# A change to a kernel

A Trainium2 kernel in Tile for eight cores. Each change is traced through the code before it is run; then its result is given, and at the end why.

## The inputs

From the reference program:

~~~python
kernel_name = 'mk_prb_d2_jaxref_r4_8b3d3a'
~~~

The reference program's inputs, by name, type and shape, before any split over the cores:

~~~text
L0_attn_x: bfloat16 [8, 1024, 256]
L0_attn_Wq: bfloat16 [256, 256]
L0_attn_Wk: bfloat16 [256, 256]
L0_attn_Wv: bfloat16 [256, 256]
L0_attn_Wo: bfloat16 [256, 256]
L0_ffn_W_gate: bfloat16 [256, 8]
L0_ffn_b_gate: bfloat16 [8]
L0_ffn_W1: bfloat16 [8, 256, 256]
L0_ffn_b1: bfloat16 [8, 256]
L0_ffn_W2: bfloat16 [8, 256, 256]
L0_ffn_b2: bfloat16 [8, 256]
L1_attn_Wq: bfloat16 [256, 256]
L1_attn_Wk: bfloat16 [256, 256]
L1_attn_Wv: bfloat16 [256, 256]
L1_attn_Wo: bfloat16 [256, 256]
L1_attn_bo: bfloat16 [256]
L1_ffn_We: bfloat16 [8, 256, 256]
L1_ffn_be: bfloat16 [8, 256]
L1_ffn_Wg: bfloat16 [256, 8]
L1_ffn_bg: bfloat16 [8]
~~~

## The kernel

This version passes the check below.

~~~python
from concourse import mybir, bass
AF = mybir.ActivationFunctionType
ALU = mybir.AluOpType
bf = mybir.dt.bfloat16
f32 = mybir.dt.float32
u32 = mybir.dt.uint32
NO_SYNC = mybir.DependencyInfo(mybir.DependencyClass.NoSync, mybir.DependencyReason.DATA)
def input_shard_spec():
    return {"L0_attn_x": (("core_a", "core_b", "hbm"), None, None)}
class K:
    def __init__(self, tc, ins, out):
        self.tc, self.nc, self.ins, self.out = tc, tc.nc, ins, out
    def consts(self):
        nc, cp = self.nc, self.cp
        ident = self.ident = cp.tile([128, 128], bf, name="ident")
        nc.gpsimd.memset(ident[:], 1.0)
        nc.gpsimd.affine_select(ident[:], ident[:], pattern=[[-1, 128]], compare_op=ALU.is_equal, fill=0.0, base=0, channel_multiplier=1)
        par = cp.tile([128, 4], f32, name="par")
        self.even = cp.tile([128, 1], f32, name="even")
        self.odd = cp.tile([128, 1], f32, name="odd")
        nc.gpsimd.memset(par[:], 1.0)
        nc.gpsimd.affine_select(par[:], par[:], pattern=[[-32, 4]], compare_op=ALU.is_ge, fill=0.0, base=0, channel_multiplier=1)
        nc.gpsimd.affine_select(par[:], par[:], pattern=[[32, 4]], compare_op=ALU.is_ge, fill=0.0, base=15, channel_multiplier=-1)
        nc.vector.reduce_sum(self.even[:], par[:], axis=mybir.AxisListType.X)
        nc.vector.tensor_scalar(self.odd[:], self.even[:], -1.0, 1.0, op0=ALU.mult, op1=ALU.add)
        self.mhalf = cp.tile([128, 4], f32, name="mhalf")
        nc.gpsimd.memset(self.mhalf[:], -0.5)
        self.iota = cp.tile([128, 8], f32, name="iota")
        self.V = []
        for l in range(2):
            v = cp.tile([128, 8, 16, 17], bf, name=f"V{l}")
            self.V.append(v)
        nc.gpsimd.memset(self.V[0][:, :, :, 16:17], 1.0)
        self.wpad = []
        for l in range(2):
            w = cp.tile([128, 4, 128], bf, name=f"wpad{l}")
            self.wpad.append(w)
    def load(self):
        nc, cp, ins = self.nc, self.cp, self.ins
        self.x = []
        xv = ins["L0_attn_x"][0].rearrange("(i p) d -> p i d", p=128)
        for g in range(2):
            self.x.append(cp.tile([128, 4, 256], bf, name=f"x{g}"))
        stage = self.stp.tile([128, 32, 256], bf, name="stage")
        self.raw = {}
        def attn_w(l, i, n, eng):
            t = stage[:, 8 * l + 2 * i:8 * l + 2 * i + 2, :]
            eng.dma_start(out=t, in_=ins[f"L{l}_attn_{n}"][:, :].rearrange("(a p) m -> p a m", p=128))
            self.raw[n, l] = t
        nc.sync.dma_start(out=self.x[0][:, 0:2, :], in_=xv[:, 0:2, :])
        nc.scalar.dma_start(out=self.x[0][:, 2:4, :], in_=xv[:, 2:4, :])
        attn_w(0, 0, "Wq", nc.sync)
        attn_w(0, 1, "Wk", nc.scalar)
        attn_w(0, 2, "Wv", nc.sync)
        nc.scalar.dma_start(out=self.x[1][:], in_=xv[:, 4:8, :])
        self.Wg, self.bg = [], []
        self.brow = []
        for l in range(2):
            self.Wg.append(cp.tile([128, 2, 8], bf, name=f"Wg{l}"))
            self.bg.append(cp.tile([128, 8], bf, name=f"bg{l}"))
            self.brow.append(cp.tile([128, 256], bf, name=f"brow{l}"))
        self.b1 = cp.tile([128, 8, 2], bf, name="b1")
        self.b2 = cp.tile([8, 256], bf, name="b2")
        self.W1 = cp.tile([128, 8, 2, 256], bf, name="W1")
        self.W2 = cp.tile([128, 8, 2, 256], bf, name="W2")
        self.We = cp.tile([128, 8, 2, 256], bf, name="We")
        self.bpad = stage[:, 16:24, :].rearrange("p e (a c) -> p e a c", c=128)
        def gate_w(l, wn, bn):
            nc.sync.dma_start(out=self.Wg[l][:], in_=ins[wn][:, :].rearrange("(a p) e -> p a e", p=128))
            nc.sync.dma_start(out=self.bg[l][:], in_=ins[bn][:].partition_broadcast(128))
        def big(t, n):
            v = ins[n][:, :, :].rearrange("e (a p) h -> p e a h", p=128)
            for q in range(4):
                nc.sync.dma_start(out=t[:, 2 * q:2 * q + 2], in_=v[:, 2 * q:2 * q + 2])
        gate_w(0, "L0_ffn_W_gate", "L0_ffn_b_gate")
        big(self.W1, "L0_ffn_W1")
        nc.sync.dma_start(out=self.b1[:], in_=ins["L0_ffn_b1"][:, :].rearrange("e (a p) -> p e a", p=128))
        nc.sync.dma_start(out=self.b2[:], in_=ins["L0_ffn_b2"][:, :])
        attn_w(0, 3, "Wo", nc.sync)
        big(self.W2, "L0_ffn_W2")
        for i, n in enumerate(("Wq", "Wk", "Wv", "Wo")):
            attn_w(1, i, n, nc.sync)
        gate_w(1, "L1_ffn_Wg", "L1_ffn_bg")
        big(self.We, "L1_ffn_We")
    def late_consts(self):
        nc = self.nc
        for l in range(2):
            nc.gpsimd.memset(self.wpad[l][:], 0.0)
            nc.gpsimd.memset(self.wpad[l][:, :, 8:9], 1.0)
            nc.gpsimd.memset(self.brow[l][:], 0.0)
        nc.sync.dma_start(out=self.brow[1][0:8, :], in_=self.ins["L1_ffn_be"][:, :])
        nc.sync.dma_start(out=self.brow[1][8:9, :], in_=self.ins["L1_attn_bo"][:].unsqueeze(0))
        for e in range(8):
            nc.gpsimd.memset(self.iota[:, e:e + 1], float(e))
        nc.gpsimd.memset(self.V[1][:, :, :, 16:17], 1.0)
        nc.gpsimd.memset(self.bpad, 0.0)
        for e in range(8):
            nc.gpsimd.tensor_copy(self.bpad[:, e, :, e:e + 1], self.b1[:, e, :].unsqueeze(2))
        yield 0.0
    def gtile(self, shape, dt, name):
        return self.gp.tile(shape, dt, name=name, tag="g")
    def transpose_weights(self, l, names, evac):
        nc = self.nc
        for n in names:
            raw = self.raw[n, l]
            ps = self.gtile([128, 2, 256], bf, "wT_ps")
            for mb in range(2):
                for nb in range(2):
                    nc.tensor.transpose(ps[:, mb, nb * 128:(nb + 1) * 128], raw[:, nb, mb * 128:(mb + 1) * 128], self.ident[:])
            t = self.cp.tile([128, 2, 256], bf, name=f"{n}T{l}")
            evac(t[:], ps[:])
            self.WT[n, l] = t
            yield 0.4
    def bias_prep(self):
        nc = self.nc
        while self.slot < 8:
            yield None
        bp = self.bpad
        self.nb1 = self.cp.tile([128, 8, 2], f32, name="nb1")
        nc.vector.tensor_scalar(self.nb1[:], self.b1[:], -1.0, None, op0=ALU.mult)
        ps = self.gtile([128, 256], f32, "b2ps")
        for e in range(8):
            for hb in range(2):
                nc.tensor.matmul(ps[:], bp[:, e, hb, :], self.W2[:, e, hb, :], start=(e + hb == 0), stop=(e == 7 and hb == 1))
        nc.vector.tensor_tensor(self.brow[0][0:8, :], ps[0:8, :], self.b2[:], op=ALU.add)
        yield 0.9
    def ln_proj(self, l, h):
        nc = self.nc
        g, o = h // 2, 2 * (h % 2)
        first = l == 0 and h == 0
        while l == 1 and h not in self.fdone:
            yield None
        src = self.x[g] if l == 0 else self.r[0, g]
        st = self.sp.tile([128, 2, 6], f32, name="st")
        mv = self.sp.tile([128, 2, 2], f32, name="mv")
        ve = self.sp.tile([128, 2], f32, name="ve")
        rs = self.sp.tile([128, 2], f32, name="rs")
        xn = self.wp.tile([128, 2, 256], bf, name="xn")
        for i in range(2):
            nc.vector.bn_stats(st[:, i, :], src[:, o + i, :])
            nc.vector.bn_aggr(mv[:, i, :], st[:, i, :])
        nc.vector.tensor_scalar(ve[:], mv[:, :, 1], 1e-5, None, op0=ALU.add)
        nc.gpsimd.tensor_tensor(rs[:], ve[:], self.mhalf[:, 0:2], op=ALU.pow)
        for i in range(2):
            nc.vector.tensor_scalar(xn[:, i, :], src[:, o + i, :], mv[:, i, 0:1], rs[:, i:i + 1], op0=ALU.subtract, op1=ALU.mult)
        yield 0.1
        yield from self.after(2)
        ps = self.gtile([128, 2, 256], bf, "xT_ps")
        for i in range(2):
            for c in range(2):
                nc.tensor.transpose(ps[:, c, i * 128:(i + 1) * 128], xn[:, i, c * 128:(c + 1) * 128], self.ident[:])
        if h % 2 == 0:
            self.xT[l, g] = self.xp.tile([128, 2, 512], bf, name="xT")
        xT = self.xT[l, g][:, :, o * 128:(o + 2) * 128]
        nc.vector.tensor_copy(xT, ps[:])
        yield 0.3
        yield from self.after(1)
        for f in range(2):
            fs = slice(f * 128, (f + 1) * 128)
            pqk = self.gtile([128, 2, 256], f32, "pqk")
            for j, n in enumerate(("Wq", "Wk")):
                for mb in range(2):
                    nc.tensor.matmul(pqk[:, j, :], self.WT[n, l][:, mb, fs], xT[:, mb, :], start=(mb == 0), stop=(mb == 1))
            q = self.qp.tile([128, 2, 256], bf, name="q")
            k = self.kp.tile([128, 256], bf, name="k")
            nc.vector.tensor_scalar(q[:, 0, :], pqk[:, 0, :], self.even[:], None, op0=ALU.mult)
            if first:
                nc.scalar.activation(q[:, 1, :], pqk[:, 0, :], AF.Copy, scale=self.odd[:])
            else:
                nc.vector.tensor_scalar(q[:, 1, :], pqk[:, 0, :], self.odd[:], None, op0=ALU.mult)
            nc.vector.tensor_copy(k[:], pqk[:, 1, :])
            self.Q[l, h, f], self.Kt[l, h, f] = q, k
            yield 0.53
        pv = self.gtile([128, 2, 256], f32, "pv")
        for j in range(2):
            for mb in range(2):
                nc.tensor.matmul(pv[:, j, :], xT[:, mb, j * 128:(j + 1) * 128], self.WT["Wv", l][:, mb, :], start=(mb == 0), stop=(mb == 1))
        nc.vector.tensor_copy(self.V[l][:, 2 * h:2 * h + 2, :, 0:16], pv[:].rearrange("p j (h d) -> p j h d", d=16))
        self.Vdone.add((l, h))
        yield 0.53
    def scores(self, slot):
        nc = self.nc
        l, h, f, kb = slot
        q0 = 128 if kb == 2 * h + 1 else 0
        S = [self.Sp.tile([128, 2, 512], f32, name="S")[:, :, 0:2 * (256 - q0)] for _ in range(2)]
        K, Q = self.Kt[l, kb // 2, f], self.Q[l, h, f]
        for r in (2, 3, 0, 1):
            rr = slice(32 * r, 32 * r + 32)
            nc.tensor.matmul(S[r // 2][:, r % 2, :], K[rr, (kb % 2) * 128:(kb % 2 + 1) * 128], Q[rr, :, q0:256],
                             start=True, stop=True, tile_position=(32 * r, 0))
        return S
    def exps(self, slot, S):
        nc = self.nc
        l, h, f, kb = slot
        w = 128 if kb == 2 * h + 1 else 256
        P = []
        for s in range(2):
            p = self.pp.tile([128, 2, 2, w], bf, name="P", tag="P")
            nc.scalar.activation(p[:].rearrange("p r a q -> p r (a q)"), S[s], AF.Exp, scale=0.25)
            if kb >= 2 * h:
                ap = p[:, :, :, 0:128]
                nc.gpsimd.affine_select(ap, ap, pattern=[[0, 2], [0, 2], [1, 128]], compare_op=ALU.is_ge, fill=0.0, base=0, channel_multiplier=-1)
            P.append(p)
        return P
    def pv(self, l, h, f, Ps):
        nc = self.nc
        O = self.gtile([128, 2, 8, 17], f32, "O")
        first, n = True, 0
        for kb in range(2 * h + 2):
            while len(Ps) < min(kb + 2, 2 * h + 2):
                yield None
            P = Ps[kb]
            last = kb == 2 * h + 1
            for qi in ((1,) if last else (0, 1)):
                for hh in range(8):
                    r, par = hh // 2, hh % 2
                    col = 0 if last else 128 * qi
                    nc.tensor.matmul(O[:, qi, hh, :], P[r // 2][:, r % 2, par, col:col + 128], self.V[l][:, kb, 8 * f + hh, :],
                                     start=first, stop=(kb == 2 * h + qi), skip_group_check=True)
                    first = False
            if kb % 4 == 3 or last:
                yield 0.4 * (kb % 4) + 0.2
        la = self.lall[:, l, h, f]
        rl = self.sp.tile([128, 2, 8], f32, name="rl")
        if f == 0:
            self.osb[l, h] = self.op.tile([128, 2, 256], bf, name="osb")
        nc.vector.tensor_scalar(la, O[:, :, :, 16], 1e-12, None, op0=ALU.max)
        nc.vector.reciprocal(rl[:], la)
        nc.vector.tensor_tensor(self.osb[l, h][:, :, f * 128:(f + 1) * 128].rearrange("p q (h d) -> p q h d", d=16),
                                O[:, :, :, 0:16], rl[:].unsqueeze(3).to_broadcast([128, 2, 8, 16]), op=ALU.mult)
    def attention(self):
        slots = [(l, h, f, kb) for l in range(2) for h in range(4) for f in range(2) for kb in range(2 * h + 2)]
        Ps = {}
        self.need(lambda: slots[0][:3] in self.Q)
        S = self.scores(slots[0])
        for n, slot in enumerate(slots):
            self.slot = n
            l, h, f, kb = slot
            u = slot[:3]
            Ps.setdefault(u, []).append(self.exps(slot, S))
            if n + 1 < len(slots):
                nx = slots[n + 1]
                self.need(lambda: nx[:3] in self.Q)
                S = self.scores(nx)
            if kb == (0 if u == slots[-1][:3] else 2 * h + 1):
                self.pvq.append((u, self.pv(*u, Ps[u])))
            self.fill(1.65 if n < 46 else 1.25)
        self.slot += 1
        while self.pvq:
            self.pump()
    def gate(self, l, g):
        nc = self.nc
        while (l, 2 * g + 1) not in self.Vdone:
            yield None
        xT = self.xT[l, g]
        ps = self.gtile([128, 4, 8], f32, "lg_ps")
        for i in range(4):
            for mb in range(2):
                nc.tensor.matmul(ps[:, i, :], xT[:, mb, i * 128:(i + 1) * 128], self.Wg[l][:, mb, :], start=(mb == 0), stop=(mb == 1))
        lg = self.sp.tile([128, 4, 8], f32, name="lg")
        nc.vector.tensor_tensor(lg[:], ps[:], self.bg[l][:].unsqueeze(1).to_broadcast([128, 4, 8]), op=ALU.add)
        mx = self.sp.tile([128, 4, 8], f32, name="mx")
        ix = self.sp.tile([128, 4, 8], u32, name="ix")
        for i in range(4):
            nc.vector.max(mx[:, i, :], lg[:, i, :])
            nc.vector.max_index(ix[:, i, :], mx[:, i, :], lg[:, i, :])
        yield 0.25
        ixf = self.sp.tile([128, 4, 2], f32, name="ixf")
        nc.vector.tensor_copy(ixf[:], ix[:, :, 0:2])
        if l == 0:
            gv = mx
        else:
            gv = self.sp.tile([128, 4, 2], f32, name="gv")
            d = self.sp.tile([128, 4], f32, name="d")
            ed = self.sp.tile([128, 4], f32, name="ed")
            nc.vector.tensor_tensor(d[:], mx[:, :, 1], mx[:, :, 0], op=ALU.subtract)
            nc.scalar.activation(ed[:], d[:], AF.Exp)
            nc.vector.tensor_scalar(d[:], ed[:], 1.0, None, op0=ALU.add)
            nc.vector.reciprocal(gv[:, :, 0], d[:])
            nc.vector.tensor_tensor(gv[:, :, 1], gv[:, :, 0], ed[:], op=ALU.mult)
        oh = self.sp.tile([128, 4, 2, 8], f32, name="oh")
        nc.vector.tensor_tensor(oh[:], self.iota[:].unsqueeze(1).unsqueeze(1).to_broadcast([128, 4, 2, 8]),
                                ixf[:].unsqueeze(3).to_broadcast([128, 4, 2, 8]), op=ALU.is_equal)
        nc.vector.tensor_tensor(oh[:], oh[:], gv[:, :, 0:2].unsqueeze(3).to_broadcast([128, 4, 2, 8]), op=ALU.mult)
        wpad = self.wpad[l]
        nc.vector.tensor_tensor(wpad[:, :, 0:8], oh[:, :, 0, :], oh[:, :, 1, :], op=ALU.add)
        yield 0.1
        yield from self.after(2)
        pt = self.gtile([128, 4, 128], bf, "wT2_ps")
        for i in range(4):
            nc.tensor.transpose(pt[:, i, :], wpad[:, i, :], self.ident[:])
        wT = self.wp.tile([128, 512], bf, name="wT")
        nc.vector.tensor_copy(wT[:], pt[:].rearrange("p i t -> p (i t)"))
        dr = self.drp.tile([8, 512], bf, name=f"wd{l}{g}")
        nc.sync.dma_start(out=dr[:, :], in_=wT[0:8, :])
        wbc = self.bp.tile([128, 8, 512], bf, name="wbc")
        nc.sync.dma_start(out=wbc[:], in_=dr[:, :].partition_broadcast(128))
        self.wT[l, g], self.wbc[l, g], self.gslot[l, g] = wT, wbc, self.slot
        yield 0.3
    def moe(self, l, g):
        nc = self.nc
        while (l, g) not in self.wbc or self.slot < self.gslot[l, g] + 4:
            yield None
        xT, wT, wbc = self.xT[l, g], self.wT[l, g], self.wbc[l, g]
        hs = self.hp.tile([128, 8, 2, 512], bf, name="hs")
        for e in range(8):
            if l == 0:
                for hb in range(2):
                    ph = self.gtile([128, 512], f32, "ph")
                    for mb in range(2):
                        nc.tensor.matmul(ph[:], self.W1[:, e, mb, hb * 128:(hb + 1) * 128], xT[:, mb, :], start=(mb == 0), stop=(mb == 1))
                    nc.vector.scalar_tensor_tensor(hs[:, e, hb, :], ph[:], self.nb1[:, e, hb:hb + 1], wbc[:, e, :], op0=ALU.max, op1=ALU.mult)
                    yield 0.53
            else:
                nc.vector.tensor_tensor(hs[:, e], xT[:], wbc[:, e, :].unsqueeze(1).to_broadcast([128, 2, 512]), op=ALU.mult)
                yield 0.1
        W = self.W2 if l == 0 else self.We
        src = self.x[g] if l == 0 else self.r[0, g]
        r = self.rp.tile([128, 4, 256], f32, name="r")
        for i in range(4):
            ts = slice(i * 128, (i + 1) * 128)
            py = self.gtile([128, 256], f32, "py")
            nc.tensor.matmul(py[:], wT[:, ts], self.brow[l][:], start=True, stop=False)
            for e in range(8):
                for hb in range(2):
                    nc.tensor.matmul(py[:], hs[:, e, hb, ts], W[:, e, hb, :], start=False, stop=(e == 7 and hb == 1))
                if e % 2:
                    yield 0.55
            nc.vector.tensor_tensor(r[:, i, :], py[:], src[:, i, :], op=ALU.add)
        self.r[l, g] = r
    def fin(self, l, h):
        nc = self.nc
        g, o = h // 2, 2 * (h % 2)
        while (l, g) not in self.r:
            yield None
        yield from self.after(1)
        osb, r = self.osb[l, h], self.r[l, g]
        pt = self.gtile([128, 2, 2, 128], bf, "oT_ps")
        for c in range(2):
            for j in range(2):
                nc.tensor.transpose(pt[:, j, c, :], osb[:, j, c * 128:(c + 1) * 128], self.ident[:])
        oT = self.wp.tile([128, 2, 2, 128], bf, name="oT")
        nc.vector.tensor_copy(oT[:], pt[:])
        yield 0.3
        yield from self.after(1)
        po = self.gtile([128, 2, 256], f32, "po")
        for j in range(2):
            for c in range(2):
                nc.tensor.matmul(po[:, j, :], oT[:, j, c, :], self.WT["Wo", l][:, c, :], start=(c == 0), stop=(c == 1))
        if l == 0:
            dst = r[:, o:o + 2, :]
        else:
            self.ob[h] = self.obp.tile([128, 2, 256], bf, name="ob")
            dst = self.ob[h][:]
        nc.vector.tensor_tensor(dst, po[:], r[:, o:o + 2, :], op=ALU.add)
        self.fdone.add(h)
        yield 0.3
        if l == 1:
            self.share(h)
            self.shared.add(h)
            yield 0.1
    def share(self, h):
        tc, nc = self.tc, self.nc
        ev = self.ep.tile([128, 8, 2, 256], bf, name="ev")
        with tc.collective(replica_groups=[list(range(8))], shared_outs=[ev[:]], sems=1) as cc:
            inc = cc.remote_dma_broadcast_einops(ev[:], self.ob[h][:], remote_sem=cc.sems[0], repeat="R p i d -> S p R i d")
            cc.wait_inc(cc.sems[0], inc, acquire=[ev[:]])
        for i in range(2):
            t = 256 * h + 128 * i
            (nc.sync, nc.scalar)[i].dma_start(out=self.out[:, t:t + 128, :].rearrange("r p d -> p r d"), in_=ev[:, :, i, :])
    def add(self, name, gen, bulk=False):
        self.queues[bulk].append((name, gen))
    def after(self, n):
        s = self.slot + (n if self.slot > 3 else 0)
        while self.slot < s and not self.rush:
            yield None
    def step(self, bulk):
        q = self.queues[bulk]
        for item in list(q):
            c = next(item[1], -1)
            if c == -1:
                q.remove(item)
                print("filler", item[0], "done at", self.slot)
            elif c is not None:
                return c
            elif bulk:
                return None
    def pump(self):
        while self.pvq:
            key, gen = self.pvq[0]
            self.need(lambda: (key[0], key[1]) in self.Vdone)
            c = next(gen, -1)
            if c != -1:
                return c
            self.pvq.pop(0)
            if key[2] == 1:
                self.done(*key[:2])
    def fill(self, cost):
        self.bank = min(self.bank + cost, 1.5 * cost)
        while self.bank > 0:
            c = [self.pump()]
            for bulk in (False, True):
                if self.bank > sum(x or 0 for x in c):
                    c.append(self.step(bulk))
            if not any(x is not None for x in c):
                break
            self.bank -= sum(x or 0 for x in c)
    def need(self, ready):
        if not ready(): print("FORCED", self.slot, [n for n, _ in self.queues[0]], [n for n, _ in self.queues[1]])
        stuck = 0
        while not ready():
            self.rush = self.step(False) is None
            if self.rush:
                self.step(True)
                stuck += 1
                assert stuck < 200
        self.rush = False
    def run(self):
        from contextlib import ExitStack
        tc, nc = self.tc, self.nc
        with ExitStack() as es:
            pool = lambda n, b: es.enter_context(tc.sbuf_pool(name=n, bufs=b))
            self.cp, self.sp, self.wp = pool("const", 1), pool("small", 4), pool("work", 3)
            self.xp, self.qp, self.kp = pool("xT", 3), pool("q", 6), pool("k", 12)
            self.pp, self.op = pool("P", 22), pool("osb", 3)
            self.bp, self.hp, self.rp = pool("wbc", 2), pool("hs", 1), pool("r", 3)
            self.stp = pool("stage", 1)
            self.ep, self.obp = pool("ev", 2), pool("ob", 2)
            self.drp = es.enter_context(tc.tile_pool(name="dr", bufs=1, space=bass.MemoryType.DRAM))
            self.Sp = es.enter_context(tc.psum_pool(name="S", bufs=3))
            self.gp = es.enter_context(tc.psum_pool(name="g", bufs=2))
            self.WT, self.xT, self.Q, self.Kt = {}, {}, {}, {}
            self.gslot = {}
            self.Vdone, self.shared, self.fdone = set(), set(), set()
            self.osb, self.wT, self.wbc, self.r, self.ob = {}, {}, {}, {}, {}
            self.rush = False
            self.queues, self.pvq, self.bank, self.credit, self.slot = ([], []), [], 0.0, 1.5, 0
            self.load()
            with tc.high_priority():
                self.consts()
            self.lall = self.cp.tile([128, 2, 4, 2, 2, 8], f32, name="lall")
            with tc.manual_schedule(engines={mybir.EngineType.PE}):
                self.main()
    def done(self, l, h):
        self.add(f"f{l}{h}", self.fin(l, h))
        if l == 0:
            self.add(f"p1{h}", self.ln_proj(1, h))
            if h % 2:
                self.add(f"g1{h // 2}", self.gate(1, h // 2))
    def main(self):
        nc = self.nc
        ve = lambda o, i: nc.vector.tensor_copy(o, i)
        self.add("wT", self.transpose_weights(0, ("Wq", "Wk", "Wv"), lambda o, i: nc.scalar.copy(o, i)))
        self.add("p00", self.ln_proj(0, 0))
        self.add("p01", self.ln_proj(0, 1))
        self.add("late", self.late_consts())
        self.add("p02", self.ln_proj(0, 2))
        self.add("p03", self.ln_proj(0, 3))
        self.add("g00", self.gate(0, 0))
        self.add("g01", self.gate(0, 1))
        self.add("wTo", self.transpose_weights(0, ("Wo",), ve), bulk=True)
        self.add("bias", self.bias_prep(), bulk=True)
        self.add("m00", self.moe(0, 0), bulk=True)
        self.add("wT1", self.transpose_weights(1, ("Wq", "Wk", "Wv", "Wo"), ve), bulk=True)
        self.add("m01", self.moe(0, 1), bulk=True)
        self.add("m10", self.moe(1, 0), bulk=True)
        self.add("m11", self.moe(1, 1), bulk=True)
        self.attention()
        self.need(lambda: 3 in self.shared)
def kernel(tc, ins, outs):
    K(tc, ins, outs[0]).run()
~~~

## The check

Each version is built for the chip and then run in the instruction-level simulator with its race detector on. The run must end, and the outputs must be finite and agree with the reference within bounds. A version can fail by a data race, a semaphore race, a deadlock, NaN or inf, wrong values, a read of memory that it has not written, or a refusal by the build. The simulator fills memory that was never written with NaN and refuses most reads of bytes that still belong to an earlier tile. Tile gives a tile its slot at its first write; tiles of one tag take their slots in the order in which the code first writes them, while other ready work may be reordered; a deadlock over slots is found when the kernel is built.

## Change 1, to the kernel above

~~~diff
--- before.py
+++ after.py
@@ -61,6 +61,7 @@
             self.brow.append(cp.tile([128, 256], bf, name=f"brow{l}"))
         self.b1 = cp.tile([128, 8, 2], bf, name="b1")
         self.b2 = cp.tile([8, 256], bf, name="b2")
+        self.be, self.bo = cp.tile([8, 256], bf, name="be"), cp.tile([1, 256], bf, name="bo")
         self.W1 = cp.tile([128, 8, 2, 256], bf, name="W1")
         self.W2 = cp.tile([128, 8, 2, 256], bf, name="W2")
         self.We = cp.tile([128, 8, 2, 256], bf, name="We")
@@ -84,19 +85,26 @@
         big(self.We, "L1_ffn_We")
     def late_consts(self):
         nc = self.nc
+        nc.sync.dma_start(out=self.be[:], in_=self.ins["L1_ffn_be"][:, :])
+        nc.sync.dma_start(out=self.bo[:], in_=self.ins["L1_attn_bo"][:].unsqueeze(0))
+        for e in range(8):
+            nc.gpsimd.memset(self.iota[:, e:e + 1], float(e))
         for l in range(2):
+            yield 0.05
+            yield from self.after(1)
             nc.gpsimd.memset(self.wpad[l][:], 0.0)
             nc.gpsimd.memset(self.wpad[l][:, :, 8:9], 1.0)
             nc.gpsimd.memset(self.brow[l][:], 0.0)
-        nc.sync.dma_start(out=self.brow[1][0:8, :], in_=self.ins["L1_ffn_be"][:, :])
-        nc.sync.dma_start(out=self.brow[1][8:9, :], in_=self.ins["L1_attn_bo"][:].unsqueeze(0))
         for e in range(8):
-            nc.gpsimd.memset(self.iota[:, e:e + 1], float(e))
+            yield 0.05
+            if e % 2:
+                yield from self.after(1)
+            nc.gpsimd.memset(self.bpad[:, e], 0.0)
+            nc.gpsimd.tensor_copy(self.bpad[:, e, :, e:e + 1], self.b1[:, e, :].unsqueeze(2))
         nc.gpsimd.memset(self.V[1][:, :, :, 16:17], 1.0)
-        nc.gpsimd.memset(self.bpad, 0.0)
-        for e in range(8):
-            nc.gpsimd.tensor_copy(self.bpad[:, e, :, e:e + 1], self.b1[:, e, :].unsqueeze(2))
-        yield 0.0
+        nc.sync.dma_start(out=self.brow[1][0:8, :], in_=self.be[:])
+        nc.sync.dma_start(out=self.brow[1][8:9, :], in_=self.bo[:])
+        self.late = True
     def gtile(self, shape, dt, name):
         return self.gp.tile(shape, dt, name=name, tag="g")
     def transpose_weights(self, l, names, evac):
@@ -113,7 +121,7 @@
             yield 0.4
     def bias_prep(self):
         nc = self.nc
-        while self.slot < 8:
+        while self.slot < 8 or not self.late:
             yield None
         bp = self.bpad
         self.nb1 = self.cp.tile([128, 8, 2], f32, name="nb1")
@@ -141,10 +149,12 @@
             nc.vector.bn_aggr(mv[:, i, :], st[:, i, :])
         nc.vector.tensor_scalar(ve[:], mv[:, :, 1], 1e-5, None, op0=ALU.add)
         nc.gpsimd.tensor_tensor(rs[:], ve[:], self.mhalf[:, 0:2], op=ALU.pow)
+        yield 0.05
+        yield from self.after(1)
         for i in range(2):
             nc.vector.tensor_scalar(xn[:, i, :], src[:, o + i, :], mv[:, i, 0:1], rs[:, i:i + 1], op0=ALU.subtract, op1=ALU.mult)
-        yield 0.1
-        yield from self.after(2)
+        yield 0.05
+        yield from self.after(1)
         ps = self.gtile([128, 2, 256], bf, "xT_ps")
         for i in range(2):
             for c in range(2):
@@ -204,6 +214,9 @@
         return P
     def pv(self, l, h, f, Ps):
         nc = self.nc
+        while self.held == "py":
+            yield None
+        self.held = "O"
         O = self.gtile([128, 2, 8, 17], f32, "O")
         first, n = True, 0
         for kb in range(2 * h + 2):
@@ -228,6 +241,7 @@
         nc.vector.reciprocal(rl[:], la)
         nc.vector.tensor_tensor(self.osb[l, h][:, :, f * 128:(f + 1) * 128].rearrange("p q (h d) -> p q h d", d=16),
                                 O[:, :, :, 0:16], rl[:].unsqueeze(3).to_broadcast([128, 2, 8, 16]), op=ALU.mult)
+        self.held = None
     def attention(self):
         slots = [(l, h, f, kb) for l in range(2) for h in range(4) for f in range(2) for kb in range(2 * h + 2)]
         Ps = {}
@@ -244,10 +258,12 @@
                 S = self.scores(nx)
             if kb == (0 if u == slots[-1][:3] else 2 * h + 1):
                 self.pvq.append((u, self.pv(*u, Ps[u])))
-            self.fill(1.65 if n < 46 else 1.25)
+            w = 0.6 if kb == 2 * h + 1 else 1.0
+            self.fill(w * (1.75 if n < 46 else 1.4))
         self.slot += 1
         while self.pvq:
-            self.pump()
+            if self.pump() is None:
+                self.step(True)
     def gate(self, l, g):
         nc = self.nc
         while (l, 2 * g + 1) not in self.Vdone:
@@ -297,11 +313,12 @@
         nc.sync.dma_start(out=wbc[:], in_=dr[:, :].partition_broadcast(128))
         self.wT[l, g], self.wbc[l, g], self.gslot[l, g] = wT, wbc, self.slot
         yield 0.3
-    def moe(self, l, g):
-        nc = self.nc
-        while (l, g) not in self.wbc or self.slot < self.gslot[l, g] + 4:
-            yield None
-        xT, wT, wbc = self.xT[l, g], self.wT[l, g], self.wbc[l, g]
+    def hidden(self, l, g):
+        nc = self.nc
+        before = {(0, 1): (0, 0), (1, 0): (0, 1), (1, 1): (1, 0)}.get((l, g))
+        while (l, g) not in self.wbc or (self.slot < self.gslot[l, g] + 5 and not self.rush) or (before and before not in self.r):
+            yield None
+        xT, wbc = self.xT[l, g], self.wbc[l, g]
         hs = self.hp.tile([128, 8, 2, 512], bf, name="hs")
         for e in range(8):
             if l == 0:
@@ -313,20 +330,31 @@
                     yield 0.53
             else:
                 nc.vector.tensor_tensor(hs[:, e], xT[:], wbc[:, e, :].unsqueeze(1).to_broadcast([128, 2, 512]), op=ALU.mult)
-                yield 0.1
+                yield 0.3
+        self.hs[l, g] = hs
+    def moe(self, l, g):
+        nc = self.nc
+        while (l, g) not in self.hs:
+            yield None
+        hs, wT = self.hs[l, g], self.wT[l, g]
         W = self.W2 if l == 0 else self.We
         src = self.x[g] if l == 0 else self.r[0, g]
         r = self.rp.tile([128, 4, 256], f32, name="r")
         for i in range(4):
             ts = slice(i * 128, (i + 1) * 128)
+            while self.held == "O":
+                yield None
+            self.held = "py"
             py = self.gtile([128, 256], f32, "py")
             nc.tensor.matmul(py[:], wT[:, ts], self.brow[l][:], start=True, stop=False)
             for e in range(8):
                 for hb in range(2):
                     nc.tensor.matmul(py[:], hs[:, e, hb, ts], W[:, e, hb, :], start=False, stop=(e == 7 and hb == 1))
-                if e % 2:
+                if e % 2 and e < 7:
                     yield 0.55
             nc.vector.tensor_tensor(r[:, i, :], py[:], src[:, i, :], op=ALU.add)
+            self.held = None
+            yield 0.55
         self.r[l, g] = r
     def fin(self, l, h):
         nc = self.nc
@@ -369,7 +397,9 @@
             t = 256 * h + 128 * i
             (nc.sync, nc.scalar)[i].dma_start(out=self.out[:, t:t + 128, :].rearrange("r p d -> p r d"), in_=ev[:, :, i, :])
     def add(self, name, gen, bulk=False):
-        self.queues[bulk].append((name, gen))
+        q = self.queues[bulk]
+        later = [i for i, (n, _) in enumerate(q) if n[0] == "h"] if not bulk and name[0] != "h" else []
+        q.insert(later[0] if later else len(q), (name, gen))
     def after(self, n):
         s = self.slot + (n if self.slot > 3 else 0)
         while self.slot < s and not self.rush:
@@ -396,7 +426,7 @@
             if key[2] == 1:
                 self.done(*key[:2])
     def fill(self, cost):
-        self.bank = min(self.bank + cost, 1.5 * cost)
+        self.bank = min(self.bank + cost, cost + 0.5)
         while self.bank > 0:
             c = [self.pump()]
             for bulk in (False, True):
@@ -411,7 +441,8 @@
         while not ready():
             self.rush = self.step(False) is None
             if self.rush:
-                self.step(True)
+                if self.step(True) is None:
+                    self.pump()
                 stuck += 1
                 assert stuck < 200
         self.rush = False
@@ -422,7 +453,7 @@
             pool = lambda n, b: es.enter_context(tc.sbuf_pool(name=n, bufs=b))
             self.cp, self.sp, self.wp = pool("const", 1), pool("small", 4), pool("work", 3)
             self.xp, self.qp, self.kp = pool("xT", 3), pool("q", 6), pool("k", 12)
-            self.pp, self.op = pool("P", 22), pool("osb", 3)
+            self.pp, self.op = pool("P", 21), pool("osb", 5)
             self.bp, self.hp, self.rp = pool("wbc", 2), pool("hs", 1), pool("r", 3)
             self.stp = pool("stage", 1)
             self.ep, self.obp = pool("ev", 2), pool("ob", 2)
@@ -430,16 +461,17 @@
             self.Sp = es.enter_context(tc.psum_pool(name="S", bufs=3))
             self.gp = es.enter_context(tc.psum_pool(name="g", bufs=2))
             self.WT, self.xT, self.Q, self.Kt = {}, {}, {}, {}
-            self.gslot = {}
+            self.gslot, self.hs = {}, {}
             self.Vdone, self.shared, self.fdone = set(), set(), set()
             self.osb, self.wT, self.wbc, self.r, self.ob = {}, {}, {}, {}, {}
-            self.rush = False
+            self.rush = self.late = False
+            self.held = None
             self.queues, self.pvq, self.bank, self.credit, self.slot = ([], []), [], 0.0, 1.5, 0
             self.load()
             with tc.high_priority():
                 self.consts()
             self.lall = self.cp.tile([128, 2, 4, 2, 2, 8], f32, name="lall")
-            with tc.manual_schedule(engines={mybir.EngineType.PE}):
+            with tc.manual_schedule(engines={mybir.EngineType.PE, mybir.EngineType.DVE, mybir.EngineType.Pool}):
                 self.main()
     def done(self, l, h):
         self.add(f"f{l}{h}", self.fin(l, h))
@@ -447,12 +479,15 @@
             self.add(f"p1{h}", self.ln_proj(1, h))
             if h % 2:
                 self.add(f"g1{h // 2}", self.gate(1, h // 2))
+                self.add(f"h1{h // 2}", self.hidden(1, h // 2))
     def main(self):
         nc = self.nc
         ve = lambda o, i: nc.vector.tensor_copy(o, i)
         self.add("wT", self.transpose_weights(0, ("Wq", "Wk", "Wv"), lambda o, i: nc.scalar.copy(o, i)))
-        self.add("p00", self.ln_proj(0, 0))
-        self.add("p01", self.ln_proj(0, 1))
+        for h in range(2):
+            p = self.ln_proj(0, h)
+            next(p)
+            self.add(f"p0{h}", p)
         self.add("late", self.late_consts())
         self.add("p02", self.ln_proj(0, 2))
         self.add("p03", self.ln_proj(0, 3))
@@ -460,8 +495,10 @@
         self.add("g01", self.gate(0, 1))
         self.add("wTo", self.transpose_weights(0, ("Wo",), ve), bulk=True)
         self.add("bias", self.bias_prep(), bulk=True)
+        self.add("h00", self.hidden(0, 0), bulk=True)
         self.add("m00", self.moe(0, 0), bulk=True)
         self.add("wT1", self.transpose_weights(1, ("Wq", "Wk", "Wv", "Wo"), ve), bulk=True)
+        self.add("h01", self.hidden(0, 1), bulk=True)
         self.add("m01", self.moe(0, 1), bulk=True)
         self.add("m10", self.moe(1, 0), bulk=True)
         self.add("m11", self.moe(1, 1), bulk=True)
~~~

### Trace

1. The diff, in order.
 - `load`: new const tiles `be` [8,256] and `bo` [1,256], bf16.
 - `late_consts`: stages the two biases in `be` and `bo`, yields between memsets, sets `late`.
 - `bias_prep`: also waits on `late`.
 - `ln_proj`: a yield between the pow and `xn`.
 - `pv` and `moe`: a `held` token around `O` and `py`.
 - `attention` and `fill`: new budgets; the final loop steps bulk work.
 - `moe` is split into `hidden` (writes `hs`) and `moe`.
 - `add`: inserts ahead of "h" names. `need`: may call `pump`.
 - Pools: `P` 22 to 21, `osb` 3 to 5.
 - `manual_schedule` gains DVE and Pool.
 - `main`: p00 and p01 are advanced once before queueing; h00 and h01 are queued, and `done` queues h10 and h11.

2. SBUF space. New consts add 512 + 512 B; `P` loses 2048 and `osb` gains 2 x 1024. Const: 68,224 with 32-byte padding (V 8704, stage 16384, W1/W2/We 24576, WT 8192, x 4096, wpad 2048, lall, brow, be, bo, b2 and the small ones). small 992 x 4 = 3968; work 9216; xT, q and k 18,432; P 43,008; osb 5120; wbc 16,384; hs 16,384; r 12,288; ev 16,384; ob 2048. Sum: 211,456. The Trainium skill's SBUF page gives about 208 KiB usable, so about 1,400 bytes remain. It fits, narrowly.

3. `late_consts` now pauses. Can `gate(0,0)` write `wpad[:, :, 0:8]` before the memset that would erase it? `step(False)` skips an item that yields None, so the slots decide. Before slot 0, `need` runs wT, then p00 through f=0.
 - Slot 0, bank 1.75: p00's f=1 (0.53) with wTo (0.4), p00's V (0.53), then p01's xn and transposes. Bank is about -0.06.
 - Slot 1, 1.05 added: pv of (0,0,0) 0.6 and p01's f=0. Bank -0.14.
 - Slot 2, 1.75 added: pv ends, p01's f=1 and V, leaving 0.55. Then `late` starts.

4. In `after`, `s = self.slot + (n if self.slot > 3 else 0)` gives no wait at slot 2. `late` yields ten times 0.05, so it ends in slot 2, or in slot 3 at latest, still without waits. `gate(0,0)` lies behind it, p02 and p03 in the queue, and writes `wpad` only in its second piece. `iota`, both `wpad`, both `brow` and `V[1]` are therefore written before their readers are emitted, and `bias_prep` checks `self.late` besides.

5. The biases. `brow[1]` is zeroed on Pool, then `[0:8]` and `[8:9]` come by DMA from `be` and `bo`, which earlier DMAs fill. The same-queue DMAs are not ordered by the queue (DMA page), but these are tile dependencies and Tile puts in the waits. A DMA may cross partitions 0 to 8. Operands are legal.

6. Manual order on PE, DVE and Pool. Data dependences point backwards in emission order; only a slot wait can point forwards. Each tag needs a look.
 - `g`, two banks: `O` and `py` are the only tiles kept across a yield; all others are evacuated in the same piece. Can both be open? `while self.held == "py"` and `while self.held == "O"` exclude it, and `held` is cleared after the evacuation. One bank always turns over.
 - `xn`, three slots: p00 and p01 are through before p02 writes, and each stays open about one slot. Four open at once does not arise.
 - small `rs`, `mv`: four slots, four ln_proj of one layer at most.

7. `q`, six slots, now in DVE order. The seventh and eighth (p03) need units (0,0,0) and (0,0,1) scored; slot 3's scores are emitted at slot 2, before p03 gets so far. The fourteenth, (1,2,1), needs (0,3,1) scored, emitted by slot 38. p12 waits for f02, which waits for `r[0,1]`. Bulk up to m01 costs about 0.9 + 8.5 + 8.8 + 1.6 + 8.5 + 8.8, and with the pv, ln, gate and fin work before p12 the total is about 64; fills 0 to 37 give about 61.6, and the wait for slot 8 and `gslot + 5` loses several more. So p12's q comes after slot 38. This closes on an estimate, not on a guard.

8. `P`, 21 slots. After the last slot n of an h=3 unit 16 are live; exps n+1, n+2 and n+3 make 18, 20 and 22. The second tile of n+3 thus needs pv begun. With three S buffers the scores of n+4 need only the first S of n+3, which a 21st `P` serves. So pv must start by the fill of n+3. If `py` holds the token, at most about 2.2 of cost remains, and fills n to n+2 give 1.05 + 1.75 + 1.75, or 3.85 at slots 39 to 41, or 3.64 at slots 71 to 73. `pump` comes first in each pass, so pv takes the token when `py` ends. It closes with some room.

9. `hs`, one buffer. h01 follows m00 in the strict bulk queue, and h10 and h11 test `before not in self.r`. So each first write is emitted after the last matmul that read the previous `hs`. `wbc` (2) and `wT` (3): gate(1,1) needs Vdone (1,3), hence fdone 3 and `r[0,1]`, so m00 and m01 are already emitted. `osb` with five: (1,1) reuses (0,0), already transposed by f00 before p10 could run. `xT` (1,1) reuses (0,0), read last by h00. `r` is unchanged in order.

10. Generator progress. A `need` waiting on `m01` while `held` is "O": `step(True)` returns None, then `self.pump()` advances pv. Could `pump` call `need` that calls `pump` without end? The inner `need` tests Vdone, whose V step follows the Q step of the same generator directly, and `step(False)` supplies it. The last unit holds "O" while its P tiles come; its Q is ready by then and its exps do not depend on moe. The final loop steps bulk when pv waits on `py`. `rush` releases `gslot + 5`. The list of `step` is copied, and `done` is called from `pump`, not inside a step.

11. `add` puts f, p and g items before a waiting h10, and h11 after it. fin items keep their order, so sharing 3 comes last. `share` with Pool in manual order: each core emits the same order, and its waits look back to `ob` and `ev`. How the collective places its instructions is not printed.

12. Values: `hs` and `py` formulas are unchanged, and the last `yield 0.55` moves past the add. `ln_proj` still reads the same mv and rs.

13. No fault was found. The riskiest access is the DVE write of the next `q` or `P` use under fixed order, closed by the budgets of steps 7 and 8; the bank pairing is closed by `while self.held == "O"`. What remains is the margin of about 1,400 spare bytes and the unseen collective. The forecast is that the version passes.

Verdict before the run: it passes the check (chance of passing: 77 in 100).

### Result

The version passed the check.

## Why change 1 passed

A near version deadlocked:

~~~text
concourse.bass_interp.DeadlockException: Deadlock detected!
Tile pqk_2012 (needed by I-2013, InstMatmult from kernel.py::173) is waiting for a slot of tag 'g' of pool 'g' (bufs=2); all of that tag's slots are held by O_1987, py_1800.
If the tiles on a line above must be live at the same time, raise bufs= for their tag or give some of them another tag.
Core 0, ins I-2014, InstMatmult from kernel.py::173 deadlocked waiting for instruction I-2013, InstMatmult from kernel.py::173 to start in instruction I-2014
Core 0, ins I-2015, InstMatmult from kernel.py::173 deadlocked waiting for instruction I-2014, InstMatmult from kernel.py::173 to start in instruction I-2015
[cut]
~~~

From that version to this one (the hunks that bear on the fault; 3 others are left out):

~~~diff
--- before.py
+++ after.py
@@ -215,4 +215,7 @@
     def pv(self, l, h, f, Ps):
         nc = self.nc
+        while self.held == "py":
+            yield None
+        self.held = "O"
         O = self.gtile([128, 2, 8, 17], f32, "O")
         first, n = True, 0
@@ -239,4 +242,5 @@
         nc.vector.tensor_tensor(self.osb[l, h][:, :, f * 128:(f + 1) * 128].rearrange("p q (h d) -> p q h d", d=16),
                                 O[:, :, :, 0:16], rl[:].unsqueeze(3).to_broadcast([128, 2, 8, 16]), op=ALU.mult)
+        self.held = None
     def attention(self):
         slots = [(l, h, f, kb) for l in range(2) for h in range(4) for f in range(2) for kb in range(2 * h + 2)]
@@ -255,9 +259,10 @@
             if kb == (0 if u == slots[-1][:3] else 2 * h + 1):
                 self.pvq.append((u, self.pv(*u, Ps[u])))
-            w = 0.45 if kb == 2 * h + 1 else 1.0
-            self.fill(w * (1.6 if n < 46 else 1.4))
+            w = 0.6 if kb == 2 * h + 1 else 1.0
+            self.fill(w * (1.75 if n < 46 else 1.4))
         self.slot += 1
         while self.pvq:
-            self.pump()
+            if self.pump() is None:
+                self.step(True)
     def gate(self, l, g):
         nc = self.nc
@@ -338,4 +343,7 @@
         for i in range(4):
             ts = slice(i * 128, (i + 1) * 128)
+            while self.held == "O":
+                yield None
+            self.held = "py"
             py = self.gtile([128, 256], f32, "py")
             nc.tensor.matmul(py[:], wT[:, ts], self.brow[l][:], start=True, stop=False)
@@ -343,7 +351,9 @@
                 for hb in range(2):
                     nc.tensor.matmul(py[:], hs[:, e, hb, ts], W[:, e, hb, :], start=False, stop=(e == 7 and hb == 1))
-                if e % 2:
+                if e % 2 and e < 7:
                     yield 0.55
             nc.vector.tensor_tensor(r[:, i, :], py[:], src[:, i, :], op=ALU.add)
+            self.held = None
+            yield 0.55
         self.r[l, g] = r
     def fin(self, l, h):
@@ -430,5 +442,6 @@
             self.rush = self.step(False) is None
             if self.rush:
-                self.step(True)
+                if self.step(True) is None:
+                    self.pump()
                 stuck += 1
                 assert stuck < 200
@@ -453,4 +466,5 @@
             self.osb, self.wT, self.wbc, self.r, self.ob = {}, {}, {}, {}, {}
             self.rush = self.late = False
+            self.held = None
             self.queues, self.pvq, self.bank, self.credit, self.slot = ([], []), [], 0.0, 1.5, 0
             self.load()
~~~

Tag "g" has two PSUM slots. Only `O` and `py` stay open across a `yield`; every other "g" tile, such as `pqk`, is filled and evacuated within one piece. The easiest break is both being open at once: the next "g" tile then has no slot, and its matmul stands in PE's fixed emission order ahead of the matmuls that would finish `O` or `py`.

`while self.held == "py"` before `O`, and `while self.held == "O"` before each `py`, make the two exclusive. `self.held = None` comes after the last DVE read of the tile, so the other slot always turns over.

The near version has no `held`. Its message says exactly this: `pqk_2012` waits for a slot of tag 'g' while "all of that tag's slots are held by O_1987, py_1800", and later matmuls wait behind I-2013. The rule comes from the message and from `bufs=2` in the code.

The token needs companions. A pv waiting on `py` yields None, so the last loop calls `self.step(True)`; a moe waiting on `O` yields None, so `need` calls `self.pump()`. Without these, emission could stall in the Python loops (not run).

On a chip. No chip run of this version is shown, and a pass in the simulator leaves that open.

The trace in hindsight. The forecast was right. Step 6 decided it, with step 10 for progress. Step 6 is incomplete on small tiles: "four ln_proj of one layer at most" leaves out that each ln_proj makes one `rs` and `mv`, so layer 1 reuses all four; those reuses follow the layer-0 reads, so the finding stands. Step 9's "`xT` (1,1) reuses (0,0), read last by h00" holds: gate(0,0) reads that tile too, but h00 waits for the `wbc` that this gate makes, so its matmuls come later. Steps 7 and 8 rest on cost estimates, not on a guard, and step 11 on the unprinted placement of the collective. The pass settles the build's space and slot doubts for this schedule only.

To carry over. When engines run in fixed emission order and several tiles share one tag, list the tiles kept open across a yield and check that they can never fill all the slots while another tile of that tag is emitted; check too that a generator waiting for the token lets its holder advance.
